# A change to a kernel

A Trainium2 kernel in raw Bass. Each change is traced through the code before it is run; then its result is given, and at the end why.

## The inputs

From the reference program:

~~~python
kernel_name = 'mk_flamingo_gated_d1_seqx_r4_7ec5dc'
~~~

The reference program's inputs, by name, type and shape:

~~~text
x: float32 [32, 112, 256]
ctx_512: float32 [32, 375, 128]
g_xattn: float32 [1]
g_ffn: float32 [1]
L0_xattn_Wq: float32 [256, 256]
L0_xattn_bq: float32 [256]
L0_xattn_Wk: float32 [128, 256]
L0_xattn_bk: float32 [256]
L0_xattn_Wv: float32 [128, 256]
L0_xattn_bv: float32 [256]
L0_xattn_Wo: float32 [256, 256]
L0_xattn_bo: float32 [256]
L0_ffn_Wg: float32 [256, 8]
L0_ffn_W1: float32 [8, 256, 1024]
L0_ffn_b1: float32 [8, 1024]
L0_ffn_W2: float32 [8, 1024, 256]
L0_ffn_b2: float32 [8, 256]
~~~

## The kernel

This version passes the check below. Parts that the changes do not touch are left out, as marked.

~~~python
import concourse.bass as bass
from concourse import mybir
from collections import namedtuple
from contextlib import ExitStack
F32 = mybir.dt.float32
F32R = mybir.dt.float32r
BF16 = mybir.dt.bfloat16
I32 = mybir.dt.int32
ALU = mybir.AluOpType
ACT = mybir.ActivationFunctionType
AXX = mybir.AxisListType.X
B, LQ, D = 32, 112, 256
LK, C = 375, 128
H, DK = 16, 16
NE, FF = 8, 1024
TOK = B * LQ
CAP = TOK * 2 // NE
NG = CAP // 128
EPS = 1e-5
# ... lines 20 to 29 left out
def wait_alone(eng, sem, count, passed):
    wait(eng, sem, count)
    if not isinstance(count, int):
        eng.sem_inc(passed, 1)
class Sems:
    def __init__(self, nc, ctx, stage):
        self.nc, self.ctx, self.stage, self.made = nc, ctx, stage, {}
    def __call__(self, name):
        if name not in self.made:
            self.made[name] = self.ctx.enter_context(self.nc.semaphore(f"{self.stage}_{name}"))
        return self.made[name]
def attention(nc, T, w, x, ctx_in, x1_out, xn_out):
    with ExitStack() as ctx:
        sem = Sems(nc, ctx, "a")
        def sb(name, shape, dt=F32):
            return ctx.enter_context(nc.sbuf_tensor("a_" + name, shape, dt))
        def banks(name, n=2):
            return [ctx.enter_context(nc.psum_tensor(f"a_{name}{i}", [128, 512], F32)) for i in range(n)]
# ... lines 48 to 51 left out
        wo, wg = sb("wo", [128, 2, D]), sb("wg", [128, 2, NE])
# ... lines 53 to 62 left out
        qp = sb("qp", [128, 3, B // 2, 2, 2 * LQ], BF16)
        kp = [sb(f"kp{i}", [128, 3, 2, KPAD], BF16) for i in range(2)]
        kst = [sb(f"kst{i}", [ROWS + 2, H, KPAD], BF16) for i in range(4)]
        V = [sb(f"V{i}", [128, 3, H, VW]) for i in range(2)]
# ... lines 67 to 82 left out
        pT = banks("pT")
        pS = banks("pS")
        pM = banks("pM")
        pO, pK = banks("pO", 1)[0], banks("pK", 1)[0]
# ... lines 87 to 111 left out
        FIRST, LAST, G = -1, B + 2, B // 4
# ... lines 113 to 116 left out
        def live(b):
            return 0 <= b < B
# ... lines 119 to 131 left out
        def x_copies(eng, g):
            for k in range(2):
# ... lines 134 to 136 left out
                else:
                    eng.activation(xnT[:, k, :], pT[k][:, 0:4 * LQ], ACT.Copy).then_inc(xnt_copied, 1)
        block = ctx.enter_context(nc.Block())
        @block.sync
        def _(sp):
# ... lines 142 to 212 left out
            for p in range(2):
                sp.wait_ge(stored[p], B // 2 * 32)
        @block.scalar
        def _(act):
# ... lines 217 to 219 left out
            def q_piece(g, k, t):
                act.wait_ge(q_ready[t], 3 * g + k + 1)
                act.activation(q_part(k, g, t), by_pair(pQ[t]), ACT.Identity, bias=bq[:, t:t + 1])\
# ... lines 223 to 236 left out
            def k_part(b, t, part):
# ... lines 238 to 242 left out
                act.activation(kp[b % 2][:, part, t, 0:LK], k_bank(b, t)[:, 0:LK], ACT.Identity, bias=bk[:, t:t + 1])\
                   .then_inc(k_cut[t], 1)
            def ct_copy(b):
                act.wait_ge(ct_ready, b + 1)
                act.activation(cT[b % 4][:], pM[1][:, 0:LK], ACT.Copy).then_inc(ct_copied, 1)
            def m_copy(b):
                act.wait_ge(mt_ready, b + 1)
                wait(act, mrow_loaded[(b - 1) % 2], 16 * ((b - 1) // 2 + 1))
                act.activation(mT[:], pM[1][0:2 * H, 0:LQ // 2].bitcast(BF16), ACT.Copy).then_inc(mt_copied, 1)
            def values(b, nth):
# ... lines 253 to 255 left out
                for c in ((0, 1) if nth == 0 else (2,)):
                    n = KCH[c][1]
                    src = v_bank(b, nth)[0:n, c % 2 * D:(c % 2 + 1) * D]
                    ins = act.activation(V[b % 2][0:n, c, :, 0:DK], src.rearrange("p (h w) -> p h w", h=H), ACT.Copy)
                ins.then_inc(v_copied, 1)
            root(0)
            act.wait_ge(bq_loaded, 16)
            act.activation(bq[:], bq_raw[:], ACT.Copy, scale=float(DK) ** -0.5).then_inc(bq_ready, 1)
            root(1)
            act.wait_ge(bq_ready, 1)
            for j in range(G):
# ... lines 267 to 275 left out
                if kb is not None:
# ... lines 277 to 281 left out
                if kb is not None:
# ... lines 283 to 291 left out
                if kb is not None:
# ... lines 293 to 297 left out
            for m in range(FIRST, LAST):
                for u in range(12):
                    if live(m + 1):
                        scores(m + 1, u)
                    if u == 0 and live(m):
                        act.wait_ge(o_ready, m + 1)
                        act.activation(O[:], pO[:, 0:4 * LQ], ACT.Copy).then_inc(o_copied, 1)
                    if u == 0 and live(m + 5):
                        k_part(m + 5, 0, 0)
                    if u == 0 and live(m - 2):
                        act.wait_ge(lg_ready, m - 1)
                        act.activation(T.lg[:, (m - 2) * NE:(m - 1) * NE], pM[0][0:LQ, 0:NE], ACT.Copy).then_inc(lg_copied, 1)
# ... lines 310 to 317 left out
                    if u == 5 and live(m):
                        act.wait_ge(cct_ready, m + 1)
                        act.activation(ccT[:], pM[0][:, 0:2 * LQ], ACT.Copy).then_inc(cct_copied, 1)
# ... lines 321 to 324 left out
                    if u == 8 and live(m - 1):
                        act.wait_ge(xt_ready, m)
                        act.activation(x2T[:], pM[0][:, 0:2 * LQ], ACT.Copy).then_inc(xt_copied, 1)
# ... lines 328 to 333 left out
        def _(dve):
            XS = 12
            def x_statistics(g):
# ... lines 337 to 344 left out
                dve.tensor_scalar(xve[p][:], xmv[p][:, :, 1], EPS, None, ALU.add).then_inc(var_ready, 1)
            def x_scale(g):
# ... lines 347 to 350 left out
                dve.tensor_tensor(xrs[p][:], xy0[:], xy0[:], ALU.mult).then_inc(xs, 1)
                dve.wait_ge(xs, XS * g + 10)
                dve.scalar_tensor_tensor(xrs[p][:], xrs[p][:], -0.5, xve[p][:], ALU.mult, ALU.mult).then_inc(xs, 1)
                dve.wait_ge(xs, XS * g + 11)
                dve.scalar_tensor_tensor(xrs[p][:], xrs[p][:], 1.5, xy0[:], ALU.add, ALU.mult).then_inc(xs, 1)
                dve.wait_ge(xs, XS * g + 12)
                if g > 0:
                    dve.sem_inc(rs_ready, 1)
            def x_norm(g, b):
                dve.tensor_scalar(xin[g % 4][:, b, :], xin[g % 4][:, b, :], xmv[g % 2][:, b, 0:1], xrs[g % 2][:, b:b + 1],
                                  ALU.subtract, ALU.mult).then_inc(xn_dve, 1)
            def q_low(g, t):
                dve.wait_ge(q_ready[t], 3 * g + 3)
                dve.tensor_scalar(q_part(2, g, t), by_pair(pQ[t]), bq[:, t:t + 1], None, ALU.add).then_inc(q_cut[t], 1)
# ... lines 365 to 369 left out
            def max_parts(b):
# ... lines 371 to 374 left out
                dve.tensor_tensor(mm[:, 1, :], nm[:], mm[:, 0, :], ALU.subtract).then_inc(m_split, 1)
# ... lines 376 to 379 left out
            def normalise(b):
                src = by_head
                dve.wait_ge(rd_ready, b + 1)
                dve.tensor_tensor(cc[b % 2][:].rearrange("p (k j w) -> p k j w", k=4, j=4), src[:, :, :, 0:DK],
                                  rd[:].unsqueeze(3).to_broadcast([LQ, 4, 4, DK]), ALU.mult).then_inc(ot_used, 1)
            def residual(b):
# ... lines 386 to 391 left out
                dve.tensor_tensor(xo[:], pM[0][0:LQ, 0:D], bo[:], ALU.add).then_inc(wo_read, 1)
                dve.wait_ge(wo_read, b + 1)
                dve.wait_ge(xb_loaded[p], 16 * (b // 2 + 1))
                dve.scalar_tensor_tensor(xo[:], xo[:], gx[0:LQ], xb[p][:], ALU.mult, ALU.add).then_inc(x1_ready, 1)
                dve.wait_ge(x1_ready, b + 1)
                dve.bn_stats(stats[:], xo[:]).then_inc(ln, 1)
            def layernorm(b, k):
                p, yb = b % 2, y[:].bitcast(I32)
                dve.wait_ge(ln, 14 * b + k + 1)
                if k == 0:
                    ins = dve.bn_aggr(mv[:], stats[:])
                elif k == 1:
                    ins = dve.tensor_scalar(var[:], mv[:, 1:2], EPS, None, ALU.add)
                elif k == 2:
                    ins = dve.tensor_scalar(yb, var[:].bitcast(I32), 1, None, ALU.logical_shift_right)
                elif k == 3:
                    ins = dve.tensor_scalar(yb, yb, -1.0, float(0x5f3759df), ALU.mult, ALU.add)
                elif k == 13:
                    ins = dve.tensor_scalar(x2[p][:], x1[p][:], mv[:, 0:1], y[:], ALU.subtract, ALU.mult)
                elif k % 3 == 1:
                    ins = dve.tensor_tensor(yy[:], y[:], y[:], ALU.mult)
                elif k % 3 == 2:
                    ins = dve.scalar_tensor_tensor(yy[:], yy[:], -0.5, var[:], ALU.mult, ALU.mult)
                else:
                    ins = dve.scalar_tensor_tensor(y[:], yy[:], 1.5, y[:], ALU.add, ALU.mult)
                ins.then_inc(x2_ready if k == 13 else ln, 1)
            x_statistics(0)
            dve.wait_ge(wq_loaded, 16)
            for k in range(2):
                dve.tensor_scalar(wq[:, k].rearrange("p t (d h) -> p t d h", h=8),
                                  wq_raw[:, k].rearrange("p (h t d) -> p t d h", h=8, t=2),
                                  float(DK) ** -0.5, None, ALU.mult).then_inc(wq_ready, 1)
# ... lines 424 to 429 left out
            for j in range(G):
# ... lines 431 to 438 left out
                if j == 0:
# ... lines 440 to 443 left out
                    dve.tensor_copy(bv_wide[:], bv_raw[:].unsqueeze(2).to_broadcast([128, 2, LQ])).then_inc(bv_ready, 1)
# ... lines 445 to 456 left out
                if j == 0:
                    dve.wait_ge(bo_ready, 1)
                    dve.tensor_tensor(bo[:], pK[0:LQ, 0:D], bo[:], ALU.add).then_inc(bo_done, 1)
# ... lines 460 to 495 left out
        def _(pool):
            def x_norm(g):
                p = g % 2
                pool.wait_ge(rs_ready, g)
                for b in range(3):
                    pool.tensor_scalar(xin[g % 4][:, b, :], xin[g % 4][:, b, :], xmv[p][:, b, 0:1], xrs[p][:, b:b + 1],
                                       ALU.subtract, ALU.mult).then_inc(xn_ready, 1)
            def ones(i, g):
                pool.wait_ge(xn_ready, 3 * g)
                pool.memset(kst[i][ROWS:ROWS + 2].bitcast(I32), 0x3F803F80).then_inc(ones_set, 1)
# ... lines 506 to 510 left out
            for t, one in marks:
                pool.affine_select(out=t[:], in_=t[:], compare_op=ALU.not_equal, fill=one, base=0,
# ... lines 513 to 515 left out
            for g in range(1, G):
                x_norm(g)
                if g >= 4:
                    ones(g - 4, g)
# ... lines 520 to 524 left out
        def _(pe):
# ... lines 526 to 548 left out
            def bank_free(m, pieces, u):
                at = [p[0] for p in pieces].index(u)
                for back in range(1, 6 * len(pieces)):
                    steps, k = divmod(at - back, len(pieces))
                    _, sem_, off, per, nth = pieces[k]
                    if live(m + steps + off):
                        pe.wait_ge(sem_, per * (m + steps + off) + nth)
# ... lines 556 to 602 left out
            def ct_transposes(b):
                pe.wait_ge(ctx_loaded[b % 2], 32 * (b // 2 + 1))
                for c, (k0, n) in enumerate(KCH):
# ... lines 606 to 622 left out
            for j in range(G):
# ... lines 624 to 635 left out
                if kb is not None:
# ... lines 637 to 647 left out
                if kb is not None:
# ... lines 649 to 659 left out
                if kb is not None:
# ... lines 661 to 676 left out
                if kb is not None:
# ... lines 678 to 680 left out
            for m in range(FIRST, LAST):
# ... lines 682 to 688 left out
                for u in range(12):
# ... lines 690 to 693 left out
                    if u == 1 and live(m - 2):
# ... lines 695 to 698 left out
                        for k in range(2):
                            last = pe.matmul(pM[0][0:LQ, 0:NE], x2T[:, k * LQ:(k + 1) * LQ], wg[:, k, :], start=(k == 0),
# ... lines 701 to 757 left out
                    if u == 9 and live(m + 6):
                        bank_free(m, B_PIECES, 9)
                        ct_transposes(m + 6)
                    if u == 9:
                        maxima_of(m + 3, 5)
                    if u == 9 and live(m):
                        bank_free(m, A_PIECES, 9)
                        pe.wait_ge(cct_copied, m + 1)
                        for k in range(2):
                            last = pe.matmul(pM[0][0:LQ, 0:D], ccT[:, k * LQ:(k + 1) * LQ], wo[:, k, :], start=(k == 0),
                                             stop=(k == 1))
                        last.then_inc(wo_ready, 1)
                    if u == 10:
                        maxima_of(m + 3, 7)
                    if u == 11 and live(m + 1):
                        for quad in range(1, 4):
                            weighted(m + 1, quad)
class Tiles:
    pass
Weights = namedtuple("Weights", "Wq bq Wk bk Wv bv Wo bo Wg g_xattn g_ffn")
def feed_forward_tiles(nc, T, ctx):
    def sb(name, shape, dt=F32):
        return ctx.enter_context(nc.sbuf_tensor(name, shape, dt))
    T.w1, T.w2 = sb("w1", [128, 2, FF]), sb("w2", [128, 8, D])
    T.w1h, T.w1l = ([sb(f"w1{p}{i}", [128, 2, FF], F32R) for i in range(2)] for p in "hl")
    T.w2hl = [sb(f"w2hl{i}", [128, 8, 2, D], F32R) for i in range(2)]
    T.w2h, T.w2l = ([w[:, :, q] for w in T.w2hl] for q in range(2))
    T.parts, T.place = sb("parts", [LQ, NE, 3, B], BF16), sb("place", [LQ, NE, 2, B])
    T.parts_e, T.place_e = sb("parts_e", [LQ, 3, B], BF16), sb("place_e", [LQ, 2, B])
    T.iota_b, T.iota_g, T.iota_p = sb("iota_b", [LQ, B]), sb("iota_g", [LQ, NG]), sb("iota_p", [LQ, 1])
    T.iota_l = sb("iota_l", [LQ, 128])
    T.hot, T.A = sb("hot", [LQ, B, NG], BF16), sb("A", [LQ, B, 5, NG], BF16)
    T.L = [sb(f"L{i}", [LQ, B // 4, 128], BF16) for i in range(4)]
    T.rt = sb("rt", [128, 5, NG])
    T.idx, T.gate = sb("idx", [128, NG], I32), sb("gate", [128, NG])
    sem = Sems(nc, ctx, "f")
# ... lines 794 to 799 stand in the diff
        ins.then_inc(T.listing, 1)
        dve.wait_ge(T.listing, at(LISTING, k))
    wait(dve, T.l_used, at(4, 0))
    dve.tensor_copy(T.parts_e[:].rearrange("p c b -> p (c b)"),
# ... lines 804 to 809 stand in the diff
       .then_inc(T.listing, 1)
# ... lines 811 to 816 stand in the diff
    dve.tensor_tensor(T.L[j][:], T.iota_l[:].unsqueeze(1).to_broadcast([LQ, n, 128]),
                      T.place_e[:, 1, j * n:(j + 1) * n].unsqueeze(2).to_broadcast([LQ, n, 128]), ALU.is_equal)\
       .then_inc(T.l_ready, 1)
def list_products(pe, T, at, pR, j):
    pe.wait_ge(T.l_ready, at(4, j + 1))
    if j == 0:
        pe.wait_ge(T.listing, at(LISTING, 6))
    for b in range(B // 4):
        k = j * (B // 4) + b
        last = pe.matmul(pR[:, 0:5 * NG], T.L[j][:, b, :], T.A[:, k].rearrange("p c g -> p (c g)"),
                         start=(k == 0), stop=(k == B - 1))
    last.then_inc(T.l_used, 1)
def list_end(dve, T, at, pR):
    def link(k, ins):
        ins.then_inc(T.listing, 1)
        dve.wait_ge(T.listing, at(LISTING, k))
    dve.wait_ge(T.l_used, at(4, 4))
    link(7, dve.tensor_copy(T.rt[:].rearrange("p c g -> p (c g)"), pR[:, 0:5 * NG]))
    wait(dve, T.idx_ready, at(2, 0))
    link(8, dve.scalar_tensor_tensor(T.idx[:], T.rt[:, 0, :], float(LQ), T.rt[:, 4, :], ALU.mult, ALU.add))
    link(9, dve.tensor_tensor(T.gate[:], T.rt[:, 1, :], T.rt[:, 2, :], ALU.add))
    link(10, dve.tensor_tensor(T.gate[:], T.gate[:], T.rt[:, 3, :], ALU.add))
    dve.tensor_scalar(T.gate[:], T.gate[:], T.gf[:], None, ALU.mult).then_inc(T.listing, 1)
def weights_high(act, T, p, at):
    act.wait_ge(T.w_loaded, at(32, 32))
    for k in range(4):
        src, h = ((T.w1, T.w1h[p]) if k < 2 else (T.w2, T.w2h[p]))
        part = (slice(None), k) if k < 2 else (slice(None), slice(4 * (k - 2), 4 * (k - 1)))
        act.activation(h[part], src[part], ACT.Copy).then_inc(T.w_high, 1)
def weights_low(eng, T, p, at, k):
    src, h, l = ((T.w1, T.w1h[p], T.w1l[p]) if k < 2 else (T.w2, T.w2h[p], T.w2l[p]))
    part = (slice(None), k) if k < 2 else (slice(None), slice(4 * (k - 2), 4 * (k - 1)))
    eng.wait_ge(T.w_high, at(4, k + 1))
    eng.tensor_tensor(l[part], src[part], h[part].bitcast(F32), ALU.subtract).then_inc(T.w_low, 1)
def load_weights(sp, T, W1, W2, rows1, rows2):
    sp.dma_start(T.w1[:], W1.rearrange("e p f -> (e p) f")[rows1].rearrange("(k p) f -> p k f", k=2))\
      .then_inc(T.w_loaded, 16)
    sp.dma_start(T.w2[:], W2.rearrange("e f d -> (e f) d")[rows2].rearrange("(k p) d -> p k d", k=8))\
# ... lines 855 to 861 stand in the diff
            return ctx.enter_context(nc.sbuf_tensor("r_" + name, shape, dt))
        def banks(name, n=2):
            return [ctx.enter_context(nc.psum_tensor(f"r_{name}{i}", [128, 512], F32)) for i in range(n)]
        en = sb("en", [LQ, EB])
        S = sb("S", [LQ, EB])
# ... lines 867 to 884 stand in the diff
                   [1.5, 2.0, 3.0], [0.125, 0.25, 0.375]]
        ROUNDS = 4 + 11
        def at(per, add):
            return add
        @block.sync
        def _(sp):
            load_weights(sp, T, W1, W2, slice(0, D), slice(0, FF))
            sp.wait_ge(T.w_loaded, 32)
        @block.gpsimd
        def _(pool):
            def then(ins):
                ins.then_inc(consts, 1)
                then.n += 1
                pool.wait_ge(consts, then.n)
            then.n = 0
            for k, row_of in enumerate(FACTORS):
                for j, f in enumerate(row_of):
                    pool.memset(factors[:, k, j:j + 1], f).then_inc(factors_set, 1)
            then(pool.iota(T.iota_b[:], pattern=[[1, B]], base=0, channel_multiplier=0, allow_small_or_imprecise_dtypes=True))
            then(pool.iota(T.iota_g[:], pattern=[[1, NG]], base=0, channel_multiplier=0, allow_small_or_imprecise_dtypes=True))
            then(pool.iota(T.iota_p[:], pattern=[[0, 1]], base=0, channel_multiplier=1, allow_small_or_imprecise_dtypes=True))
            then(pool.iota(T.iota_l[:], pattern=[[1, 128]], base=0, channel_multiplier=0, allow_small_or_imprecise_dtypes=True))
            then(pool.memset(ones[:], 1.0))
            then(pool.memset(same[:], 1.0))
            Q = B // 2
            blocks = same[:].rearrange("p (e q) -> p e q", q=Q)
            then(pool.affine_select(out=blocks, in_=blocks, compare_op=ALU.is_ge, fill=0.0, base=0,
                                    pattern=[[-Q, NE], [0, Q]], channel_multiplier=1))
            then(pool.affine_select(out=blocks, in_=blocks, compare_op=ALU.is_ge, fill=0.0, base=Q - 1,
# ... lines 914 to 919 stand in the diff
        def _(act):
# ... lines 921 to 927 stand in the diff
            for h in range(2):
                last = pe.transpose(pT[:, h * LQ:(h + 1) * LQ], Sr[:, h * 128:(h + 1) * 128], T.ident[0:LQ, 0:LQ])
            last.then_inc(pe_done, 1)
            pe.wait_ge(consts, 9)
# ... lines 932 to 945 stand in the diff
            for h in range(2):
# ... lines 947 to 952 stand in the diff
            n = [0]
            def link(ins):
                n[0] += 1
                ins.then_inc(v, 1)
                dve.wait_ge(v, n[0])
            link(dve.tensor_scalar(en[:].rearrange("p (e b) -> p e b", e=NE), T.lg[:].rearrange("p (b e) -> p e b", e=NE),
                                   -87.0, None, ALU.max))
            dve.wait_ge(act_done, 1)
            link(dve.tensor_scalar(en[:], en[:], 1.0, None, ALU.add))
# ... lines 962 to 979 stand in the diff
                                            accum_out=cnt[:, j:j + 1])
                ins.then_inc(counted, 1)
            def best(k, at, r):
                dve.wait_ge(summed, k + 1)
                dve.scalar_tensor_tensor(held[r][:, 0:3], pC[:, 0:3], float(CAP), tries[:], ALU.is_ge, ALU.mult)\
                   .then_inc(v, 1)
                dve.wait_ge(v, at + 1)
                dve.tensor_reduce(held[1 - r][:, 3:4], held[r][:], mybir.AxisListType.X, ALU.max).then_inc(v, 1)
                dve.wait_ge(v, at + 2)
            for k in range(4):
                counts()
                best(k, n[0], k % 2)
# ... lines 992 to 1040 stand in the diff
    with ExitStack() as ctx:
        sem = Sems(nc, ctx, "e")
        def sb(name, shape, dt=F32):
            return ctx.enter_context(nc.sbuf_tensor("e_" + name, shape, dt))
        def banks(name, n=2):
            return [ctx.enter_context(nc.psum_tensor(f"e_{name}{i}", [128, 512], F32)) for i in range(n)]
        b1raw, b1s = sb("b1raw", [64, 128]), sb("b1s", [128, 64])
        b1s_of = [sb(f"b1e{i}", [128, 8]) for i in range(2)]
        b2s = [sb(f"b2s{i}", [128, D]) for i in range(2)]
        idx, gate = [sb(f"idx{i}", [128, NG], I32) for i in range(2)], [sb(f"gate{i}", [128, NG]) for i in range(2)]
        ex = sb("ex", [128, NG, D])
        exh, exl = sb("exh", [128, 2, CAP], F32R), sb("exl", [128, 2, CAP], F32R)
        hid = [sb(f"hid{i}", [128, 512]) for i in range(4)]
        hh, hl = sb("hh", [128, 8, CAP], F32R), sb("hl", [128, 8, CAP], F32R)
        y = [sb(f"y{i}", [128, D]) for i in range(NG)]
        p1, p2, pT, pR = banks("p1", 3), banks("p2"), banks("pT"), banks("pR", 1)[0]
        b1_loaded, b1_t, b1_c, b1_e = sem("b1_loaded"), sem("b1_t"), sem("b1_c"), sem("b1_e")
        b2_loaded = [sem("b2_loaded0"), sem("b2_loaded1")]
        gathered, added = [sem("gathered0"), sem("gathered1")], sem("added")
        xt_ready, xh_done, xl_done = sem("xt_ready"), sem("xh_done"), sem("xl_done")
        h_ready, hh_done, hl_done = sem("h_ready"), sem("hh_done"), sem("hl_done")
        y_ready, y_half, y_read, y_done, passed = sem("y_ready"), sem("y_half"), sem("y_read"), sem("y_done"), sem("passed")
        block = ctx.enter_context(nc.Block())
        def run(eng, step):
            def static(s):
                step(s // 2, s % 2, lambda off: 0 <= s + off < NE)
            static(-1)
            static(0)
            with eng.Fori(0, (NE - 4) // 2) as i:
                for r in (1, 2):
                    step(i, r, lambda off: True)
            for s in range(NE - 3, NE):
                static(s)
        def count(i, r, off, per, add):
            return i * (2 * per) + ((r + off) * per + add)
        def of(i, r, off):
            return lambda per, add: count(i, r, off, per, add)
        def fills(i, r, off, per, add=0):
            return i * per + ((r + off) // 2 * per + add)
# ... lines 1080 to 1096 left out
        def _(pool):
            def step(i, r, live):
                if live(1):
# ... lines 1100 to 1102 left out
                    wait_alone(pool, T.listing, count(i, r, 1, LISTING, LISTING), passed)
# ... lines 1104 to 1111 left out
                if live(0):
                    wait_alone(pool, added, count(i, r, -1, 16 * NG, 16 * NG), passed)
                    for g in range(NG):
                        wait_alone(pool, y_done, count(i, r, 0, NG, g + 1), passed)
                        pool.indirect_dma_start(out=out, out_offset=bass.IndirectOffsetOnAxis(ap=idx[r % 2][:, g:g + 1], axis=0),
                                                in_=y[g][:], in_offset=None, compute_op=ALU.add).then_inc(added, 16)
            run(pool, step)
            pool.wait_ge(added, NE * NG * 16)
        @block.scalar
        def _(act):
            act.wait_ge(b1_t, 1)
            act.activation(b1s[:], pT[0][:, 0:64], ACT.Copy).then_inc(b1_c, 1)
            act.wait_ge(b1_c, 1)
            def step(i, r, live):
                if live(0):
                    b1e = b1s_of[r % 2]
                    act.activation(b1e[:], b1s[:, bass.ds(count(i, r, 0, 8, 0), 8)], ACT.Copy).then_inc(b1_e, 1)
                    act.wait_ge(b1_e, count(i, r, 0, 1, 1))
                    for c, (g0, g1) in enumerate(CHUNK):
                        n = (g1 - g0) * 128
                        for f in range(8):
# ... lines 1133 to 1135 left out
                            act.activation(hid[k % 4][:, 0:n], p1[k % 3][:, 0:n], ACT.Gelu, bias=b1e[:, f:f + 1])
                            act.activation(hh[:, f, g0 * 128:g1 * 128], p1[k % 3][:, 0:n], ACT.Gelu, bias=b1e[:, f:f + 1])\
                               .then_inc(hh_done, 1)
                def scaled(g):
                    act.wait_ge(y_read, count(i, r, 0, NG, g + 1))
                    act.activation(y[g][:], y[g][:], ACT.Copy, scale=gate[r % 2][:, g:g + 1]).then_inc(y_done, 1)
                def tokens_high(c):
                    g0, g1 = CHUNK[c]
                    for kk in range(2):
                        act.wait_ge(xt_ready, count(i, r, 1, 4, 2 * c + kk + 1))
                        act.activation(exh[:, kk, g0 * 128:g1 * 128], pT[kk][:, 0:(g1 - g0) * 128], ACT.Copy)\
# ... lines 1147 to 1164 left out
        def _(dve):
            def step(i, r, live):
                new = of(i, r, 2)
                first = isinstance(i, int) and i == 0 and r == 0
                near = of(i, r, 1)
                def at(per):
                    return count(i, r, 2, per, 0)
                if live(0):
                    for c, (g0, g1) in enumerate(CHUNK):
                        n = (g1 - g0) * 128
                        for f in range(8):
                            k, cols = 8 * c + f, slice(g0 * 128, g1 * 128)
                            dve.wait_ge(hh_done, count(i, r, 0, 16, k + 1))
                            dve.tensor_tensor(hl[:, f, cols], hid[k % 4][:, 0:n], hh[:, f, cols].bitcast(F32),
                                              ALU.subtract).then_inc(hl_done, 1)
                            if first:
                                if k in (1, 3, 5, 7):
                                    list_rows(dve, T, near, (k - 1) // 2)
                                if k == 12:
                                    list_end(dve, T, near, pR)
                            else:
                                if live(2) and k == 1:
                                    list_start(dve, T, new, at)
                                if live(2) and k in (4, 7, 10, 13):
                                    list_rows(dve, T, new, (k - 4) // 3)
                    dve.wait_ge(b2_loaded[r % 2], fills(i, r, 0, 16, 16))
                def result(g):
                    dve.wait_ge(y_ready, count(i, r, 0, NG, g + 1))
                    wait(dve, added, count(i, r, -1, 16 * NG, 16 * NG))
                    dve.tensor_tensor(y[g][:], p2[g % 2][:, 0:D], b2s[r % 2][:], ALU.add).then_inc(y_half, 1)
                    dve.wait_ge(y_half, count(i, r, 0, NG, g + 1))
                    dve.tensor_tensor(y[g][:], p2[g % 2][:, D:2 * D], y[g][:], ALU.add).then_inc(y_read, 1)
                def tokens_low(c):
                    g0, g1 = CHUNK[c]
                    for kk in range(2):
                        dve.wait_ge(xh_done, count(i, r, 1, 4, 2 * c + kk + 1))
                        dve.tensor_tensor(exl[:, kk, g0 * 128:g1 * 128], pT[kk][:, 0:(g1 - g0) * 128],
                                          exh[:, kk, g0 * 128:g1 * 128].bitcast(F32), ALU.subtract).then_inc(xl_done, 1)
                if live(0):
                    for g in range(4):
                        result(g)
                        if live(1):
                            weights_low(dve, T, (r + 1) % 2, of(i, r, 1), g)
                        if live(2) and g == 2 and not first:
                            list_end(dve, T, new, pR)
                        if g == 2 and first:
                            list_start(dve, T, new, at)
# ... lines 1212 to 1217 stand in the diff
                if live(0):
                    result(4)
                if first:
                    list_rows(dve, T, new, 1)
                if live(1):
                    tokens_low(1)
                if first:
                    list_rows(dve, T, new, 2)
                if live(0):
                    result(5)
                if first:
                    list_rows(dve, T, new, 3)
                if live(0):
                    result(6)
                if first:
                    list_end(dve, T, new, pR)
            run(dve, step)
        @block.tensor
        def _(pe):
            pe.wait_ge(b1_loaded, 16)
            pe.transpose(pT[0][:, 0:64], b1raw[:], T.ident[0:64, 0:64]).then_inc(b1_t, 1)
            pe.wait_ge(b1_c, 1)
            def step(i, r, live):
                first = isinstance(i, int) and i == 0 and r == 0
                if live(0):
                    wh, wl = T.w1h[r % 2], T.w1l[r % 2]
                    pe.wait_ge(T.w_low, count(i, r, 0, 4, 4))
                    for c, (g0, g1) in enumerate(CHUNK):
                        n, cols = (g1 - g0) * 128, slice(g0 * 128, g1 * 128)
                        pe.wait_ge(xl_done, count(i, r, 0, 4, 2 * c + 2))
                        for f in range(8):
                            if 8 * c + f >= 3:
                                pe.wait_ge(hh_done, count(i, r, 0, 16, 8 * c + f - 2))
                            fs, j = slice(f * 128, (f + 1) * 128), 0
                            for k in range(2):
                                for w, v in ((wh, exh), (wh, exl), (wl, exh)):
                                    last = pe.matmul(p1[(8 * c + f) % 3][:, 0:n], w[:, k, fs], v[:, k, cols], start=(j == 0), stop=(j == 5))
                                    j += 1
                            last.then_inc(h_ready, 1)
                            if first and 8 * c + f == 10:
                                for j in range(4):
                                    list_products(pe, T, of(i, r, 1), pR, j)
                def second(g0, g1):
# ... lines 1261 to 1272 left out
                if live(0):
                    second(0, 2)
                if live(0) and live(2) and not first:
                    for j in range(4):
                        list_products(pe, T, new, pR, j)
                if live(0):
                    second(2, 4)
# ... lines 1280 to 1289 left out
                if live(0):
                    second(4, 5)
# ... lines 1292 to 1294 left out
                if live(0):
                    second(5, NG)
                if first:
                    for j in range(4):
                        list_products(pe, T, new, pR, j)
            run(pe, step)
def flamingo_gated_layer(nc, x, ctx_512, g_xattn, g_ffn, Wq, bq, Wk, bk, Wv, bv, Wo, bo, Wg, W1, b1, W2, b2, out):
    T = Tiles()
    x, out = x.rearrange("b p d -> (b p) d"), out.rearrange("b p d -> (b p) d")
    xn = nc.dram_tensor("xn_scratch", [TOK, D], F32, kind="Internal").ap()
    with ExitStack() as ctx:
        T.lg = ctx.enter_context(nc.sbuf_tensor("lg", [LQ, B * NE], F32))
        T.ident = ctx.enter_context(nc.sbuf_tensor("ident", [128, 128], F32))
        T.identb = ctx.enter_context(nc.sbuf_tensor("identb", [128, 128], BF16))
        T.gf = ctx.enter_context(nc.sbuf_tensor("gf", [128, 1], F32))
# ... lines 1310 to 1316 left out
_OUTS = [((B, LQ, D), 'float32')]
def kernel(**inputs):
# ... lines 1319 to 1328 left out
    for i, (shape, dtype) in enumerate(_OUTS):
# ... lines 1330 to 1335 left out
~~~

## The check

Each version is built for the chip and then run in the instruction-level simulator with its race detector on. The run must end, and the outputs must be finite and agree with the reference within bounds. A version can fail by a data race, a semaphore race, a deadlock, NaN or inf, wrong values, a read of memory that it has not written, or a refusal by the build. The simulator fills memory that was never written with NaN and refuses most reads of bytes that still belong to an earlier tile.

## Change 1, to the kernel above

~~~diff
--- before.py
+++ after.py
@@ -794,6 +794,8 @@
     T.w_loaded, T.w_high, T.w_low = sem("w_loaded"), sem("w_high"), sem("w_low")
     T.listing, T.l_ready, T.l_used, T.idx_ready = sem("listing"), sem("l_ready"), sem("l_used"), sem("idx_ready")
     T.passed = sem("passed")
+    T.spot, T.spot_i = sb("spot", [LQ, NE * B]), [sb(f"spot_i{i}", [LQ, NE * B], I32) for i in range(3)]
+    T.spot_set, T.spots = sem("spot_set"), sem("spots")
 LISTING = 11
 def list_start(dve, T, at, expert):
     def link(k, ins):
@@ -804,6 +806,11 @@
                     T.parts[:].rearrange("p e c b -> p (e c b)")[:, bass.ds(expert(3 * B), 3 * B)]).then_inc(T.listing, 1)
     link(2, dve.tensor_copy(T.place_e[:].rearrange("p c b -> p (c b)"),
                             T.place[:].rearrange("p e c b -> p (e c b)")[:, bass.ds(expert(2 * B), 2 * B)]))
+    list_hot(dve, T, at)
+def list_hot(dve, T, at):
+    def link(k, ins):
+        ins.then_inc(T.listing, 1)
+        dve.wait_ge(T.listing, at(LISTING, k))
     link(3, dve.tensor_tensor(T.hot[:], T.place_e[:, 0].unsqueeze(2).to_broadcast([LQ, B, NG]),
                               T.iota_g[:].unsqueeze(1).to_broadcast([LQ, B, NG]), ALU.is_equal))
     dve.tensor_tensor(T.A[:, :, 0, :], T.hot[:], T.iota_b[:].unsqueeze(2).to_broadcast([LQ, B, NG]), ALU.mult)\
@@ -811,6 +818,18 @@
     dve.tensor_tensor(T.A[:, :, 1:4, :].rearrange("p b c g -> p c b g"), T.hot[:].unsqueeze(1).to_broadcast([LQ, 3, B, NG]),
                       T.parts_e[:].unsqueeze(3).to_broadcast([LQ, 3, B, NG]), ALU.mult).then_inc(T.listing, 1)
     dve.tensor_scalar(T.A[:, :, 4, :], T.hot[:], T.iota_p[:], None, ALU.mult).then_inc(T.listing, 1)
+def all_places(dve, T):
+    pi, hi_i, lo_i = T.spot_i
+    dve.wait_ge(T.spot_set, 1)
+    dve.tensor_scalar(pi[:].rearrange("p (c h) -> p h c", h=2), T.spot[:].rearrange("p (h c) -> p h c", h=2), -1.0, -1.0,
+                      ALU.mult, ALU.add).then_inc(T.spots, 1)
+    dve.wait_ge(T.spots, 1)
+    dve.tensor_scalar(hi_i[:], pi[:], 7, None, ALU.logical_shift_right).then_inc(T.spots, 1)
+    dve.tensor_scalar(lo_i[:], pi[:], 127, None, ALU.bitwise_and).then_inc(T.spots, 1)
+    dve.wait_ge(T.spots, 3)
+    for q, whole in enumerate((hi_i, lo_i)):
+        dve.tensor_copy(T.place[:, :, q, :], whole[:].rearrange("p (e b) -> p e b", e=NE)).then_inc(T.spots, 1)
+    dve.wait_ge(T.spots, 5)
 def list_rows(dve, T, at, j):
     n = B // 4
     wait(dve, T.l_used, at(4, j - 3))
@@ -855,7 +874,6 @@
       .then_inc(T.w_loaded, 16)
 def routing(nc, T, W1, W2):
     EB = NE * B
-    BIG = 4096.0
     with ExitStack() as ctx:
         sem = Sems(nc, ctx, "r")
         def sb(name, shape, dt=F32):
@@ -867,18 +885,24 @@
         Sr = sb("Sr", [LQ, EB])
         ST = sb("ST", [128, 2 * LQ])
         junk = sb("junk", [128, 3, 2 * LQ], BF16)
-        tries, gap = sb("tries", [128, 3]), sb("gap", [128, 3])
+        tries = sb("tries", [128, 3])
         held = [sb(f"held{i}", [128, 4]) for i in range(2)]
         power = sb("power", [128, 1])
+        passing, low = [sb(f"passing{i}", [128, 1]) for i in range(2)], [sb(f"low{i}", [128, 1]) for i in range(2)]
+        hits = sb("hits", [128, 3], BF16)
         factors = sb("factors", [128, 5, 3])
         cnt, ceq, row = sb("cnt", [128, 3], BF16), sb("ceq", [128, 1], BF16), sb("row", [128, 1], BF16)
-        need, off = sb("need", [128, 1]), sb("off", [128, 1])
-        gt, eq, cum, sel, ones = (sb(n, [128, 2 * LQ]) for n in ("gt", "eq", "cum", "sel", "ones"))
+        quota = sb("quota", [128, 1])
+        gt, eq, eqs, gts, cum, sel, ones = (sb(n, [128, 2 * LQ]) for n in ("gt", "eq", "eqs", "gts", "cum", "sel", "ones"))
+        apart = sb("apart", [LQ, B // 4, 128])
         same, below = sb("same", [128, 128], BF16), sb("below", [128, 128], BF16)
-        pi, hi_i, lo_i = (sb(n, [LQ, EB], I32) for n in ("pi", "hi_i", "lo_i"))
+        pi, hi_i, lo_i = (sb(n, [LQ, B], I32) for n in ("pi", "hi_i", "lo_i"))
+        pF = banks("pF", 1)[0]
+        gaps, base = [pF[:, 16 + 4 * i:19 + 4 * i] for i in range(3)], sb("base", [128, 3])
         pT, pC, pP, pR = banks("pT", 1)[0], banks("pC", 1)[0], banks("pP", 1)[0], banks("pR", 1)[0]
         v, pe_done, act_done, consts = sem("v"), sem("pe_done"), sem("act_done"), sem("consts")
-        factors_set = sem("factors_set")
+        factors_set, factors_in = sem("factors_set"), sem("factors_in")
+        parts_set, far, last_rows = sem("parts_set"), sem("far"), sem("last_rows")
         counted, summed = sem("counted"), sem("summed")
         block = ctx.enter_context(nc.Block())
         FACTORS = [[2.0 ** 32, 2.0 ** 64, 2.0 ** 96], [2.0 ** 8, 2.0 ** 16, 2.0 ** 24], [4.0, 16.0, 64.0],
@@ -914,6 +938,18 @@
                                     pattern=[[Q, NE], [0, Q]], channel_multiplier=-1))
             then(pool.affine_select(out=below[:], in_=same[:], compare_op=ALU.is_ge, fill=0.0, base=-1,
                                     pattern=[[1, 128]], channel_multiplier=-1))
+            first, second, third = (T.parts[:, :, k, :] for k in range(3))
+            s_of = S[:].rearrange("p (e b) -> p e b", e=NE)
+            pool.wait_ge(v, 4)
+            pool.tensor_copy(first, s_of).then_inc(parts_set, 1)
+            pool.wait_ge(parts_set, 1)
+            pool.tensor_tensor(s_of, s_of, first, ALU.subtract).then_inc(parts_set, 1)
+            pool.wait_ge(parts_set, 2)
+            pool.tensor_copy(second, s_of).then_inc(parts_set, 1)
+            pool.wait_ge(parts_set, 3)
+            pool.tensor_tensor(third, s_of, second, ALU.subtract).then_inc(parts_set, 1)
+            pool.wait_ge(parts_set, 4)
+            pool.tensor_copy(T.parts_e[:], T.parts[:, 0]).then_inc(T.listing, 1)
             for k in range(4):
                 weights_low(pool, T, 0, at, k)
         @block.scalar
@@ -921,7 +957,17 @@
             act.wait_ge(v, 1)
             act.activation(en[:].rearrange("p (e b) -> p e b", e=NE), en[:].rearrange("p (e b) -> p e b", e=NE), ACT.Exp, scale=-1.0)\
                .then_inc(act_done, 1)
+            act.wait_ge(factors_set, 15)
+            act.activation(pF[:, 0:15], factors[:].rearrange("p a b -> p (a b)"), ACT.Copy).then_inc(factors_in, 1)
             weights_high(act, T, 0, at)
+            act.wait_ge(T.listing, 2)
+            n = B // 4
+            for b in range(n):
+                ins = act.activation(apart[:, b], T.iota_l[:], ACT.Abs, scale=-1.0, bias=T.place_e[:, 1, 3 * n + b:3 * n + b + 1])
+            ins.then_inc(far, 1)
+            act.wait_ge(far, 1)
+            act.activation(T.L[3][:], apart[:], ACT.Relu, scale=-1.0, bias=ones[0:LQ, 0:1]).then_inc(last_rows, 1)
+            act.activation(T.spot[:], pP[0:LQ, 0:EB], ACT.Copy).then_inc(T.spot_set, 1)
         @block.tensor
         def _(pe):
             pe.wait_ge(v, 4)
@@ -932,14 +978,11 @@
             def total(k):
                 pe.wait_ge(counted, k)
                 pe.matmul(pC[:, 0:3], same[:], cnt[:], start=True, stop=True).then_inc(summed, 1)
-            for k in range(5):
+            for k in range(ROUNDS):
                 total(k + 1)
-            with pe.Fori(0, (ROUNDS - 5) // 2) as i:
-                for r in range(2):
-                    total(i * 2 + 6 + r)
             pe.wait_ge(counted, ROUNDS + 1)
-            pe.matmul(pC[:, 0:1], same[:], cnt[:, 0:1], start=True, stop=True)
-            pe.matmul(pC[:, 1:2], below[:], ceq[:], start=True, stop=True).then_inc(summed, 1)
+            pe.matmul(pC[:, 0:1], same[:], cnt[:, 0:1], start=True, stop=False)
+            pe.matmul(pC[:, 0:1], below[:], ceq[:], start=False, stop=True).then_inc(summed, 1)
             pe.wait_ge(counted, ROUNDS + 2)
             pe.matmul(pC[:, 2:3], below[:], row[:], start=True, stop=True).then_inc(summed, 1)
             pe.wait_ge(counted, ROUNDS + 3)
@@ -947,6 +990,8 @@
                 last = pe.transpose(pP[0:LQ, h * 128:(h + 1) * 128], sel[:, h * LQ:(h + 1) * LQ], T.ident[:])
             last.then_inc(summed, 1)
             for j in range(4):
+                if j == 3:
+                    pe.wait_ge(last_rows, 1)
                 list_products(pe, T, at, pR, j)
         @block.vector
         def _(dve):
@@ -962,18 +1007,11 @@
             link(dve.reciprocal(S[:], en[:]))
             link(dve.tensor_scalar(Sr[:].rearrange("p (h c) -> p h c", h=2), S[:].rearrange("p (c h) -> p h c", h=2),
                                    2.0 ** 64, 2.0 ** -62, ALU.mult, ALU.max))
-            def by_expert(ap):
-                return ap.rearrange("p (e b) -> p e b", e=NE)
-            first, second, third = (T.parts[:, :, k, :] for k in range(3))
-            link(dve.tensor_copy(first, by_expert(S[:])))
-            link(dve.tensor_tensor(by_expert(S[:]), by_expert(S[:]), first, ALU.subtract))
-            link(dve.tensor_copy(second, by_expert(S[:])))
-            link(dve.tensor_tensor(third, by_expert(S[:]), second, ALU.subtract))
             dve.wait_ge(pe_done, 1)
             link(dve.tensor_copy(ST[:], pT[:, 0:2 * LQ]))
             link(dve.memset(held[0][:, 3:4], 2.0 ** -62))
-            dve.wait_ge(factors_set, 15)
-            link(dve.tensor_scalar(tries[:], factors[:, 0, :], held[0][:, 3:4], None, ALU.mult))
+            dve.wait_ge(factors_in, 1)
+            link(dve.tensor_scalar(tries[:], pF[:, 0:3], held[0][:, 3:4], None, ALU.mult))
             def counts():
                 for j in range(3):
                     ins = dve.tensor_scalar(junk[:, j], ST[:], tries[:, j:j + 1], None, ALU.is_ge, ALU.add,
@@ -992,49 +1030,62 @@
                 n[0] += 2
                 now = held[1 - k % 2][:, 3:4]
                 if k < 3:
-                    link(dve.tensor_scalar(tries[:], factors[:, k + 1, :], now, None, ALU.mult))
+                    link(dve.tensor_scalar(tries[:], pF[:, 3 * k + 3:3 * k + 6], now, None, ALU.mult))
             link(dve.tensor_scalar(power[:].bitcast(I32), now.bitcast(I32), 0x7F800000, None, ALU.bitwise_and))
-            link(dve.tensor_scalar(gap[:], factors[:, 4, :], power[:], None, ALU.mult))
-            link(dve.tensor_scalar(tries[:], gap[:], now, None, ALU.add))
-            base = n[0]
-            def fraction(k, at, r):
+            link(dve.tensor_scalar(gaps[0], pF[:, 12:15], power[:], None, ALU.mult))
+            link(dve.tensor_scalar(tries[:], gaps[0], now, None, ALU.add))
+            def step_of(r):
+                return gaps[r % 3][:, 0:1]
+            def raised(r, old):
+                return dve.scalar_tensor_tensor(low[r % 2][:], step_of(r), passing[r % 2][:], old, ALU.mult, ALU.add)
+            for r in range(ROUNDS - 4):
                 counts()
-                dve.tensor_scalar(gap[:], gap[:], 0.25, None, ALU.mult).then_inc(v, 1)
-                best(k, at + 1, r)
-                dve.tensor_scalar(tries[:], gap[:], held[1 - r][:, 3:4], None, ALU.add).then_inc(v, 1)
-                dve.wait_ge(v, at + 4)
-            fraction(4, base, 0)
-            with dve.Fori(0, (ROUNDS - 5) // 2) as i:
-                for r in range(2):
-                    fraction(i * 2 + 5 + r, i * 8 + (base + 4 + 4 * r), 1 - r)
-            n[0] = base + 4 * (ROUNDS - 4)
-            cand = held[1][:, 3:4]
+                if r > 0:
+                    n[0] += 1
+                    raised(r - 1, now).then_inc(v, 1)
+                    now = low[(r - 1) % 2][:]
+                if r < ROUNDS - 5:
+                    link(dve.tensor_scalar(gaps[(r + 1) % 3], gaps[r % 3], 0.25, None, ALU.mult))
+                    link(dve.tensor_scalar(base[:], gaps[(r + 1) % 3], now, None, ALU.add))
+                dve.wait_ge(v, n[0])
+                dve.wait_ge(summed, r + 5)
+                link(dve.tensor_scalar(hits[:], pC[:, 0:3], float(CAP), None, ALU.is_ge, ALU.add, accum_out=passing[r % 2][:]))
+                if r < ROUNDS - 5:
+                    link(dve.scalar_tensor_tensor(tries[:], step_of(r).to_broadcast([128, 3]), passing[r % 2][:], base[:], ALU.mult,
+                                                  ALU.add))
+            link(raised(ROUNDS - 5, now))
+            cand = low[(ROUNDS - 5) % 2][:]
             dve.tensor_scalar(gt[:], ST[:], cand, None, ALU.is_gt, ALU.add, accum_out=cnt[:, 0:1])
             dve.tensor_scalar(eq[:], ST[:], cand, None, ALU.is_equal, ALU.add, accum_out=ceq[:]).then_inc(counted, 1)
             dve.wait_ge(counted, ROUNDS + 1)
-            link(dve.tensor_tensor_scan(cum[:], ones[:], eq[:], 0.0, ALU.mult, ALU.add))
+            n[0] += 3
+            dve.tensor_tensor_scan(eqs[:], ones[:], eq[:], 0.0, ALU.mult, ALU.subtract).then_inc(v, 1)
             dve.wait_ge(summed, ROUNDS + 1)
-            link(dve.tensor_scalar(need[:], pC[:, 0:1], -1.0, float(CAP), ALU.mult, ALU.add))
-            link(dve.tensor_copy(off[:], pC[:, 1:2]))
-            link(dve.tensor_scalar(cum[:], cum[:], off[:], need[:], ALU.add, ALU.is_le))
-            link(dve.tensor_tensor(cum[:], cum[:], eq[:], ALU.mult))
-            link(dve.tensor_tensor(sel[:], cum[:], gt[:], ALU.add))
-            link(dve.tensor_tensor_scan(cum[:], ones[:], sel[:], 0.0, ALU.mult, ALU.add))
+            dve.tensor_scalar(quota[:], pC[:, 0:1], float(CAP), 0.0, ALU.subtract, ALU.min).then_inc(v, 1)
+            dve.tensor_tensor_scan(gts[:], ones[:], gt[:], 0.0, ALU.mult, ALU.add).then_inc(v, 1)
+            dve.wait_ge(v, n[0])
+            link(dve.scalar_tensor_tensor(cum[:], eqs[:], quota[:], gts[:], ALU.max, ALU.subtract))
             dve.tensor_copy(row[:], cum[:, 2 * LQ - 1:2 * LQ]).then_inc(counted, 1)
+            link(dve.scalar_tensor_tensor(eq[:], eqs[:], quota[:], eq[:], ALU.is_ge, ALU.mult))
+            link(dve.tensor_tensor(sel[:], eq[:], gt[:], ALU.add))
             dve.wait_ge(summed, ROUNDS + 2)
-            link(dve.tensor_scalar(off[:], pC[:, 2:3], -(BIG + 1.0), None, ALU.add))
-            link(dve.scalar_tensor_tensor(sel[:], cum[:], off[:], sel[:], ALU.add, ALU.mult))
-            dve.tensor_scalar(sel[:], sel[:], BIG, None, ALU.add).then_inc(counted, 1)
+            link(dve.tensor_copy(quota[:], pC[:, 2:3]))
+            dve.scalar_tensor_tensor(sel[:], cum[:], quota[:], sel[:], ALU.add, ALU.mult).then_inc(counted, 1)
             dve.wait_ge(summed, ROUNDS + 3)
-            link(dve.tensor_copy(pi[:].rearrange("p (c h) -> p h c", h=2), pP[0:LQ, 0:EB].rearrange("p (h c) -> p h c", h=2)))
-            link(dve.tensor_scalar(hi_i[:], pi[:], 7, None, ALU.logical_shift_right))
-            link(dve.tensor_scalar(lo_i[:], pi[:], 127, None, ALU.bitwise_and))
-            link(dve.tensor_copy(T.place[:, :, 0, :], by_expert(hi_i[:])))
-            link(dve.tensor_copy(T.place[:, :, 1, :], by_expert(lo_i[:])))
+            link(dve.tensor_scalar(pi[:].rearrange("p (c h) -> p h c", h=2),
+                                   pP[0:LQ, 0:EB].rearrange("p (h c) -> p h c", h=2)[:, :, 0:B // 2], -1.0, -1.0, ALU.mult, ALU.add))
+            dve.tensor_scalar(hi_i[:], pi[:], 7, None, ALU.logical_shift_right).then_inc(v, 1)
+            dve.tensor_scalar(lo_i[:], pi[:], 127, None, ALU.bitwise_and).then_inc(v, 1)
+            n[0] += 2
+            dve.wait_ge(v, n[0])
+            dve.tensor_copy(T.place_e[:, 0], hi_i[:])
+            dve.tensor_copy(T.place_e[:, 1], lo_i[:]).then_inc(T.listing, 1)
+            dve.wait_ge(T.listing, 2)
             dve.wait_ge(consts, 9)
-            list_start(dve, T, at, lambda per: 0)
-            for j in range(4):
+            list_hot(dve, T, at)
+            for j in range(3):
                 list_rows(dve, T, at, j)
+            dve.sem_inc(T.l_ready, 1)
             list_end(dve, T, at, pR)
 def experts(nc, T, xn, W1, b1, W2, b2, out):
     CHUNK = [(0, 4), (4, NG)]
@@ -1212,6 +1263,7 @@
                 if live(1):
                     tokens_low(0)
                 if not live(0):
+                    all_places(dve, T)
                     list_start(dve, T, new, at)
                 if first:
                     list_rows(dve, T, new, 0)
~~~

### Trace

1. Hunks in order.
 - Tiles: adds `T.spot` [112,256], three `T.spot_i` I32, semaphores `spot_set`, `spots`.
 - `list_start` is split; `list_hot` holds links 3 to 6. `all_places` is new.
 - Routing tiles: new PSUM bank `pF`, `gaps`, `base`, `passing`, `low`, `hits`, `quota`, `eqs`, `gts`, `apart`; `pi`, `hi_i`, `lo_i` shrink to [LQ,B].
 - Pool: builds `T.parts` and `T.parts_e`, incrementing `T.listing`.
 - ACT: copies factors to `pF`, builds `T.L[3]`, copies `pP` to `T.spot`.
 - PE: rounds unrolled, `pC[:, 0:1]` accumulates two products, `last_rows` wait before j = 3.
 - DVE: new search, selection, places, three `list_rows` and `dve.sem_inc(T.l_ready, 1)`.
 - Experts: `all_places` before `list_start` when `not live(0)`.

2. Space in experts. Persistent tiles: weights 81920 bytes, lists about 15750, new 4096. Experts tiles: `hh`/`hl` 57344, `exh`/`exl` 14336, `hid` 8192, `ex` and `y` 7168 each, the rest about 3000. With `lg` and the identities the total is near 201000 bytes against about 208 KiB. The margin is over 5 KiB. Routing uses five PSUM banks. The order of allocation against attention is left out.

3. Does Pool race on `S`? `pool.wait_ge(v, 4)` follows maximum, add, reciprocal and `Sr`. DVE never reads `S` after `Sr`. Each Pool step waits on `parts_set` 1 to 4. `v` = 4 needs only ACT's exp, which waits for `v` = 1, so no cycle forms.

4. `pF`: Pool's 15 memsets, then ACT after `factors_set` 15, then DVE after `factors_in` 1. ACT does not touch the bank again, so no collision. `factors[:, k + 1, :]` becomes columns 3k+3 to 3k+6, and row 4 is 12:15. All writes there are fp32 and each DVE instruction has at most one PSUM tensor input; Pool never touches the bank.

5. Search by hand, ROUNDS = 15, r = 0..10.
 - r = 0: counts gives `counted` 5; `gaps[1]` and `base` are linked; `summed` 5; hits; tries = step·passing + base.
 - r = 1: `raised(0)` is counted in n, writes `low[0]`, and the link for `gaps[2]` waits for it before `base` reads it.
 - r = 2: `gaps[0]` is rewritten after `raised(0)` completed; `raised(1)` reads `gaps[1]`.
 - r = 10: `raised(9)` writes `low[1]`, `dve.wait_ge(v, n[0])` covers it, then `raised(10)` writes `low[0]`, and `cand` is `low[0]`.
 Steps run from 2^-3 to 2^-23 of the power, so the sums are exact, and the three tries are equally spaced (0.125, 0.25, 0.375). Passing 0 to 3 selects the same threshold as the former maximum.

6. Selection values. `eqs` = −(equal so far). `quota` = min(gt + equal before − 896, 0). `eqs >= quota` is the old test negated. `max(eqs, quota) - gts` is minus the selected count. `row` carries at most 224 in magnitude, exact in bf16. The final `sel` is −rank or 0, and ·(−1) −1 gives rank−1 or −1. For −1, the high part is never in 0..6 under either kind of shift, so `hot` is zero there and low 127 does no harm.

7. `pC`: PE's start=True, then start=False add on one column. `quota` reads it before `row` raises `counted` to 17, and only then PE writes column 2. `quota` is overwritten after the linked `eq`. These are ordered.

8. `pP` readers: DVE makes `pi` (linked), then the `place_e` copies raise `T.listing`; ACT copies `pP` only after `listing` 2. No two-engine read overlaps. Layout: `[:, :, 0:B // 2]` takes c = 0..15 of both halves, giving b = 2c + h for expert 0. Correct.

9. `T.listing`: Pool +1, DVE +1, both waits are for 2, and every later increment follows DVE's own wait. Then 3, 4, 5, 6, and 7 to 11 in `list_end`: total 11 = LISTING. ACT's reads of `ones` and `iota_l` precede Pool's increment through `consts`. |place − iota| then relu(1 − ·) yields the one-hot for rows 24..31.

10. `all_places` runs at s = −1 only. `spots` counts 1, 3, 5 match the five increments. `T.spot` was written in the routing block. `count(-1, 1, 2, per, 0)` = per, expert 1, whose place is now ready by `dve.wait_ge(T.spots, 5)`. Fine.

11. `T.l_ready` in routing. DVE lines: link(3) waits; then three A instructions, three `list_rows` for j = 0, 1, 2, each `.then_inc(T.l_ready, 1)`. The helper's counts there are −3, −2, −1; its body is left out, but no increment is needed for them. Then `dve.sem_inc(T.l_ready, 1)` follows with no wait in front. Who guarantees that this increment is the fourth? The Trainium skill's PSUM page says a sequencer-only semaphore operation waits only for earlier instructions to be dispatched, not completed. Six instructions fit in VectorE's queue of 8, so the sequencer can reach the increment while A or L[0] is still being written.

12. Consequence: PE waits `l_ready` ≥ 1, 2, 3 for j = 0, 1, 2. With the early increment, ≥ 1 can be met before L[0] lands, ≥ 2 with only L[0] done, ≥ 3 with only L[0] and L[1] done. For j = 0 `listing` 6 proves only A. For j = 3, value 4 does need all increments, and `last_rows` covers L[3]. Is there another order for L[0..2]? None printed. The other printed DVE `sem_inc`, on `rs_ready`, stands right behind `dve.wait_ge(xs, XS * g + 12)`; this one has no such wait. The waits can be met by different increments.

13. Weighing: values, counts, PSUM use and space all close. The one open place is the bare `dve.sem_inc(T.l_ready, 1)`, which makes three PE waits ambiguous; an unordered read of `T.L` follows from it. If the sequencer's increment were held behind the engine's work the version would pass, so doubt remains. The forecast is a semaphore race on `l_ready`.

Verdict before the run: it fails with a semaphore race (chance of passing: 42 in 100).

### Result

The version read memory that it had not written, or went out of bounds.

~~~text
RuntimeError: Attempt to read data for sbuf tensor L0 (id: 94) accessed memory that's potentially conflicting with
  - a_kp1 (line 45, 
~~~

## Trying a fix

Steps 11 and 12 found this fault. `L0` is the tile whose products wait for `l_ready` 1; the early `dve.sem_inc(T.l_ready, 1)` supplies that count while the bytes still belong to attention's `a_kp1`, allocated at line 45. The message is cut after that.

~~~diff
--- before.py
+++ after.py
@@ -1086,4 +1086,5 @@
             for j in range(3):
                 list_rows(dve, T, at, j)
+            dve.wait_ge(T.l_ready, 3)
             dve.sem_inc(T.l_ready, 1)
             list_end(dve, T, at, pR)
~~~

The wait for 3 holds the bare increment until `L[0]` to `L[2]` have landed, so counts 1, 2 and 3 again come only from `list_rows`, in VectorE order. The increment makes 4, the total that the experts count from, and no cycle forms because these writes need nothing from `list_products`. The later code was possibly never reached: a slip in `all_places` or in the values could still show. That leaves a modest risk. Chance of passing: 86 in 100.

The patched version passed the check.

The run confirms that the wait for 3 removes the early read and that no later fault was hidden, within the check; the patched version was not run on a chip. The patch cures the fault and keeps the whole change. It adds no needless order on VectorE: the next call, `list_end`, begins with a wait for `l_used` 4, which needs the three tiles anyway.

## Why change 1 failed

The rule comes from the PSUM page of the Trainium skill: an increment attached to an engine instruction fires when that instruction completes, while one issued by the sequencer waits only for dispatch. Before the change all four `list_rows` calls in routing carried their own `.then_inc(T.l_ready, 1)`, so each count stood for a tile already written. The same early increment can occur on a chip, where PE could multiply stale bytes and give wrong lists.

The trace in hindsight. Steps 11 and 12 reached the fault, but step 13 forecast the wrong form of failure. It put the ambiguous wait first and treated the read as something that "follows from it". What was not asked is what `L[0]` holds when the wait is met early. In routing, `list_rows` with j = 0 is the first write of `T.L[0]`, so PE's read finds bytes of an earlier stage, which the stated check refuses.

Step 12 is right that `listing` 6 proves only A. The A products must therefore finish first, so the exposed window for j = 0 is the writing of `L[0]` itself.

Step 9 has one order reversed: ACT's reads of `ones` and `iota_l` come after Pool's increment of `T.listing`, because ACT waits for `listing` 2. It is Pool's writes of those tiles that precede the increment through `consts`. That slip does not bear on the failure.

To carry over. When a bare `sem_inc` stands in for an engine's increment, check, for each wait that it could meet early, that it comes after the increments which that wait should count, or after the wait itself; dispatch of earlier instructions does not give that order. If a waiter can pass early, ask whether its operand has ever been written, since this check may then report the read instead of a semaphore race.
